# A change to a kernel

A Trainium2 kernel in raw Bass. Each change is traced through the code before it is run; then its result is given, and at the end why.

## The inputs

From the reference program:

~~~python
kernel_name = 'mk_xattn_ffn_d1_seqx_r2_35db0b'
~~~

The reference program's inputs, by name, type and shape:

~~~text
x: float32 [8, 1024, 512]
ctx_1024: float32 [8, 64, 512]
L0_xattn_ln_l_w: float32 [512]
L0_xattn_ln_l_b: float32 [512]
L0_xattn_ln_c_w: float32 [512]
L0_xattn_ln_c_b: float32 [512]
L0_xattn_Wq: float32 [512, 1024]
L0_xattn_Wkv: float32 [512, 2048]
L0_xattn_Wo: float32 [1024, 512]
L0_xattn_bo: float32 [512]
L0_ffn_clip_x: float32 [1]
L0_ffn_clip_down: float32 [1]
L0_ffn_w_gate: float32 [1408, 512]
L0_ffn_w_up: float32 [1408, 512]
L0_ffn_w_down: float32 [512, 1408]
~~~

## The kernel

This version passes the check below. Parts that the changes do not touch are left out, as marked.

~~~python
import numpy as np
import concourse.bass as bass
import concourse.mybir as mybir
from contextlib import ExitStack
fp32 = mybir.dt.float32
fp16 = mybir.dt.float16
bf16 = mybir.dt.bfloat16
i32 = mybir.dt.int32
ALU = mybir.AluOpType
ACT = mybir.ActivationFunctionType
AX = mybir.AxisListType
P = 128
NB, NTOK, D = 8, 1024, 512
SEQ, H, DH = 64, 16, 64
INNER = H * DH
FF = 1408
GT = 512
NG = NB * NTOK // GT
TT = GT // P
DC = D // P
IC = INNER // P
KT = 8
KS = SEQ // KT
FT = FF // P
NCTX = NB * SEQ
EPS = 1e-5
CLIP = 11.0
# ... lines 28 to 40 left out
UNITS = FT + DC
# ... lines 42 to 68 left out
def attention(nc, ctx, sem, keep, vectors, ctx_in, wq, wkv, wo, x_in, w_gate, w_up, w_down, kv_d, fold_d, x1_d, gate_up_q, down_q):
    sb = lambda n, s, d: ctx.enter_context(nc.sbuf_tensor(n, s, d))
    M = sb("M", [P, 2, DC, KT, P], fp16)
    kvb = sb("kvb", [P, 2, 2, IC, SEQ], fp16)
    cT = sb("cT", [P, 2, DC, NCTX], fp16)
    y = sb("y", [P, 2, D], fp32)
    y16 = sb("y16", [P, 2, 2, D], fp16)
    yT = sb("yT", [P, 2, 2, DC, GT], fp16)
    x = sb("x", [P, 4, TT, D], fp32)
    E = sb("E", [P, 2, KT, GT], fp32)
    p16 = sb("p16", [P, PSLOTS, 2, GT], fp16)
    VW = sb("VW", [P, 2, KT, D], fp16)
    esum = sb("esum", [P, GT], fp32)
    rtok = sb("rtok", [P, TT, H], fp32)
    rexp = sb("rexp", [P, TT, H, KS], fp32)
    stage = E[:, 1].rearrange("p t n -> p (t n)").bitcast(fp16).rearrange("p (k a q n) -> p k a q n", k=4, a=2, q=2)
# ... lines 85 to 92 left out
    inv = sb("ffn_row_inv", [P, 2], fp32)
    magic = keep.magic
    cx, cf = E[:, 0, 0:TT], E[:, 0, TT:KT]
# ... lines 96 to 107 stand in the diff
    vec_rows = raw[0:4 * DC, 4 * P:5 * P]
    q_parts_flat = raw[:, 5 * P:6 * P].bitcast(fp16).rearrange("p (a n) -> p a n", a=2)
    bias_rows_sb, bias_sel = rexp[0:H].rearrange("p t h s -> p (t h s)"), p16[:, :, :, :].rearrange("p k a n -> p (k a n)")[:, 2 * DC * INNER:].bitcast(fp32)[:, 0:NCTX]
# ... lines 111 to 117 left out
    SL, SB, SC, WK, WQ, WV, WO = 0, 1, 2, 4, 5, 6, 7
    sc = sb("operand_scales", [P, 2, 8], fp32)
    ccol = sb("context_cols", [P, 2, DC], fp32)
# ... lines 121 to 126 stand in the diff
    po = [ctx.enter_context(nc.psum_tensor(f"po{i}", [P, 512], fp32)) for i in range(2)]
    pd = ctx.enter_context(nc.psum_tensor("pd", [P, 512], fp32))
    x_loaded = [sem(f"x_loaded{i}") for i in range(4)]
    x1_stored = [sem(f"x1_stored{i}") for i in range(4)]
    keys_loaded, values_loaded, kv_stored = sem("keys_loaded"), sem("values_loaded"), sem("kv_stored")
    made, ld_vec, ld_c, ld_w, ld_misc = sem("const_made"), sem("ld_vec"), sem("ld_c"), [[sem(f"ld_w{k}_{c}") for c in range(DC)] for k in range(4)], sem("ld_misc")
    const_turned, step, sig = sem("const_turned"), sem("open_step"), sem("clip_exp")
    c_centred, c_turned, c_hi, c_full, c_lo = sem("c_centred"), sem("c_turned"), sem("c_hi"), sem("c_full"), sem("c_lo")
    w_hi, w_lo = [sem("wk_hi"), sem("wv_hi")], [sem("wk_lo"), sem("wv_lo")]
# ... lines 136 to 139 left out
    spread_in, spread_out, scales = sem("spread_in"), sem("spread_out"), sem("scales")
    qb_ready, qb_split = sem("qb_ready"), sem("qb_split")
    bias_rows, rows_out, bias_all, biases = sem("bias_rows"), sem("rows_out"), sem("bias_all"), sem("biases")
# ... lines 143 to 153 left out
    magic_set, f_loaded, f_step, f_known = sem("magic_set"), sem("f_loaded"), sem("f_step"), sem("f_known")
    f_scaled, f_rounded, f_spilled = sem("f_scaled"), sem("f_rounded"), sem("f_spilled")
    keep.done = dict(scores=scores, m_psum=m_psum, v_psum=v_psum, f_spilled=f_spilled, x1_stored=x1_stored, x1_seen=x1_seen)
    xg = x_in.rearrange("b (j t p) d -> (b j) p t d", j=2, p=P)
    M2 = M[:, :, :, :, :].rearrange("p a c t (w u) -> p a c t w u", w=2)
    fold_units = fold_d.rearrange("a q r t n -> a (q r t) n").rearrange("a (h k p) n -> a k p h n", h=2, p=P)
    last_p16 = yT[:, :, :, :, :].rearrange("p j a c n -> p (j a c n)").rearrange("p (t a n) -> p t a n", t=KT, a=2)
    unit_tiles = lambda u: (2 * u, 2 * u + 1) if u < FT else ()
    unit_size = lambda u: 2 * D if u < FT else FF
    fold_operand = lambda b, kind: kv16[kind][:, 0] if b == 0 else kvb[:, kind]
    scaled_before = lambda u: 2 * min(u, FT) + max(u - FT, 0)
    def probs(g, a, t):
        return last_p16[:, t, a] if g == NG - 1 else p16[:, (KT * g + t) % PSLOTS, a]
# ... lines 167 to 169 left out
        if v > 0:
            eng.wait_ge(s, v)
    def keys_folded_in(s):
# ... lines 173 to 179 stand in the diff
        return po[n % 2][:].rearrange("p (b s) -> p b s", b=NB)
    def on_sync(sp):
        def load_keys(b):
# ... lines 183 to 187 left out
        def store_kv(kind):
            sp.wait_ge(kv_hi[kind], IC)
            sp.wait_ge(kv_lo[kind], IC)
            sp.dma_start(kv_d[:, :, kind].rearrange("b p n -> p b n"),
                         kv16[kind].rearrange("p b a c s -> p b (a c s)")).then_inc(kv_stored, 16)
            sp.wait_ge(kv_stored, 16 * kind + 16)
        def load_opening():
# ... lines 195 to 199 left out
            for c in range(DC):
                sp.dma_start(wq32[:, c], wq_of[:, c]).then_inc(ld_w[1][c], 16)
            for c in range(DC):
                sp.dma_start(wk32[:, c], wkv_of[0][:, c]).then_inc(ld_w[0][c], 16)
# ... lines 204 to 206 left out
            sp.dma_start(keep.bo[:], bo.rearrange("(a n) -> a n", a=1).broadcast_to((P, D))).then_inc(ld_misc, 16)
            sp.dma_start(keep.clips[:, 0:1], clip_x.rearrange("(a n) -> a n", a=1).broadcast_to((P, 1))).then_inc(ld_misc, 16)
            sp.dma_start(keep.clips[:, 1:2], clip_down.rearrange("(a n) -> a n", a=1).broadcast_to((P, 1))).then_inc(ld_misc, 16)
            for c in range(DC):
                sp.dma_start(wv32[:, c], wkv_of[1][:, c]).then_inc(ld_w[2][c], 16)
# ... lines 212 to 214 left out
        def turn(g, t):
            sp.wait_ge(y_lo, 4 * g + t + 1)
            if t == 0:
                wait(sp, scores, 8 * (g - 1))
            sp.dma_start_transpose(yT[:, g % 2, :, :, t * P:(t + 1) * P].rearrange("p a c n -> p (a c) n"),
                                   y16[:, t % 2].rearrange("p a n -> p (a n)")).then_inc(y_turned[t % 2], 16)
# ... lines 221 to 231 left out
            for a in range(2):
                sp.dma_start(VW[:, a], fold_d[a].rearrange("q r t n -> (q r) t n")).then_inc(fold_loaded, 16)
        def load_unit(u):
# ... lines 235 to 241 stand in the diff
                    sp.dma_start(raw[:, k * D:(k + 1) * D], src).then_inc(f_loaded, 16)
            else:
                sp.dma_start(raw[:], w_down.rearrange("(c p) i -> c p i", p=P)[u - FT]).then_inc(f_loaded, 16)
# ... lines 245 to 249 left out
            else:
                sp.dma_start(down_q.rearrange("(c p) i -> c p i", p=P)[u - FT], quant[:]).then_inc(f_spilled, 16)
        def store_x1(g):
# ... lines 253 to 262 stand in the diff
            load_x(g)
        load_keys(1)
        store_kv(1)
        for s in range(STEPS):
            if 1 < s <= UNITS + 1:
                spill_unit(s - 2)
            if 1 <= s <= UNITS:
                load_unit(s - 1)
            if s + 1 < NG:
                turn(s + 1, 0)
                turn(s + 1, 1)
            if 4 <= s + 2 < NG:
                load_x(s + 2)
            if s + 1 < NG:
                turn(s + 1, 2)
                turn(s + 1, 3)
# ... lines 279 to 285 left out
            if bv is not None and bv + 1 < NB:
                load_values(bv + 1)
            if bv is not None and 1 <= bv and bv + 1 < NB:
# ... lines 289 to 291 left out
    def on_gpsimd(pool):
        do = Counter(pool, made)
        do(nc.gpsimd.memset(keep.ident32[:], 0.0))
        do(nc.gpsimd.affine_select(out=keep.ident32[:], in_=keep.ident32[:], compare_op=ALU.not_equal, fill=1.0,
                                   base=0, pattern=[[-1, P]], channel_multiplier=1))
        do(nc.gpsimd.memset(keep.head_rows[:], 1.0))
        do(nc.gpsimd.affine_select(out=keep.head_rows[:], in_=keep.head_rows[:], compare_op=ALU.is_ge, fill=0.0,
                                   base=0, pattern=[[1, P]], channel_multiplier=-KS))
        do(nc.gpsimd.affine_select(out=keep.head_rows[:], in_=keep.head_rows[:], compare_op=ALU.is_ge, fill=0.0,
                                   base=KS - 1, pattern=[[-1, P]], channel_multiplier=KS))
        nc.gpsimd.memset(magic[:, 0:1], MAGIC).then_inc(magic_set, 1)
        nc.gpsimd.memset(magic[:, 1:2], -MAGIC).then_inc(magic_set, 1)
# ... lines 304 to 308 left out
        def bias(g, t):
            pool.wait_ge(ln_y, 4 * g + t + 1)
            nc.gpsimd.tensor_tensor(x[:, g % 4, t], x[:, g % 4, t], keep.bo[:], ALU.add).then_inc(x_biased, 1)
        def add_up(g, t):
            pool.wait_ge(exps, 8 * g + t + 1)
            if t == 1:
                wait(pool, dens, g)
                nc.gpsimd.tensor_tensor(esum[:], E[:, g % 2, 0], E[:, g % 2, 1], ALU.add).then_inc(sums, 1)
# ... lines 317 to 323 stand in the diff
                                      cT[:, a, c].rearrange("p (b t s) -> p b s t", b=NB, s=KS)).then_inc(c_ordered, 1)
        pool.wait_ge(ld_misc, 48)
        for t in range(TT):
            bias(0, t)
        for s in range(NG):
            more = s + 1 < NG
            for t in range(1, KT):
# ... lines 331 to 333 left out
            if 1 <= s <= UNITS:
                round_unit(s - 1)
    def on_scalar(act):
        def high_y(g, t):
            act.wait_ge(ln_y, 4 * g + t + 1)
            wait(act, y_turned[t % 2], 32 * g + 16 * (t // 2))
            nc.scalar.activation(y16[:, t % 2, 0], y[:, t % 2], ACT.Copy).then_inc(y_hi, 1)
        def fold_key(b, u):
            act.wait_ge(m_psum, 8 * b + u + 1)
            nc.scalar.activation(M2[:, 0, u // 2, :, u % 2, :], ring[u % 4][:].rearrange("p (t u) -> p t u", t=KT),
                                 ACT.Copy, scale=mcol[:, u // 2:u // 2 + 1]).then_inc(m_hi, 1)
# ... lines 345 to 349 left out
        def fold(s, u):
            if keys_folded_in(s) is not None:
                fold_key(keys_folded_in(s), u)
            elif values_folded_in(s) is not None:
                fold_value(values_folded_in(s), u)
        def cap(g, t):
            act.wait_ge(scores, 8 * g + t + 1)
            if g % 2 == 1:
                act.wait_ge(fold_spilled[t // 2], 32 * ((g - 1) // 2) + 32)
# ... lines 359 to 366 stand in the diff
            act.wait_ge(capped, 8 * g + t + 1)
            nc.scalar.activation(E[:, g % 2, t], E[:, g % 2, t], ACT.Relu, scale=-1.0, bias=keep.bounds[:, 0:1]).then_inc(floored, 1)
        def exp(g, t):
            act.wait_ge(floored, 8 * g + t + 1)
            nc.scalar.activation(E[:, g % 2, t], E[:, g % 2, t], ACT.Exp, bias=keep.bounds[:, 1:2]).then_inc(exps, 1)
# ... lines 372 to 378 stand in the diff
            else:
                wait(act, outs, 4 * (g - 1) if t < PSLOTS - KT else 4 * g)
            nc.scalar.activation(probs(g, 0, t), E[:, g % 2, t], ACT.Copy).then_inc(prob_hi, 1)
# ... lines 382 to 386 left out
        def scale_unit(u):
            act.wait_ge(f_known, u + 1)
            for k in range(2) if u < FT else range(1):
                part = slice(k * D, (k + 1) * D) if u < FT else slice(0, FF)
                nc.scalar.activation(raw[:, part], raw[:, part], ACT.Identity, scale=inv[:, k:k + 1], bias=magic[:, 0:1]).then_inc(f_scaled, 1)
        def weight_high(kind, chunks):
            for c in chunks:
# ... lines 394 to 400 stand in the diff
            act.wait_ge(kv_ready[kind], n + 1)
            nc.scalar.activation(half_of(kind, 0, n), pair_product(n), ACT.Copy).then_inc(kv_hi[kind], 1)
        def q_high(n):
            if n == 0:
                act.wait_ge(scales, 3)
            act.wait_ge(q_turned, n + 1)
            nc.scalar.activation(keep.wqT16[:, 0, n, :], ring[n % 4][:], ACT.Copy, scale=sc[:, 0, WQ:WQ + 1]).then_inc(q_hi, 1)
        def wo_high():
# ... lines 409 to 414 stand in the diff
            nc.scalar.activation(cT[:, 0, c, :], ring[c][:], ACT.Identity, scale=ccol[:, 0, c:c + 1], bias=ccol[:, 1, c:c + 1]).then_inc(c_hi, 1)
            nc.scalar.activation(cf[:, c], ring[c][:], ACT.Identity, scale=ccol[:, 0, c:c + 1], bias=ccol[:, 1, c:c + 1]).then_inc(c_full, 1)
# ... lines 417 to 423 stand in the diff
        q_high(1)
# ... lines 425 to 446 stand in the diff
                exp(s, t)
# ... lines 448 to 460 stand in the diff
    def on_vector(dve):
        def norm_stats(g):
# ... lines 463 to 471 left out
        def norm_rstd(g):
            base = LN_STEPS * g + 2 * TT
            dve.wait_ge(ln_step, base)
            nc.vector.tensor_scalar(rv[:], mv[:, :, 1], 1.0 + EPS, EPS * EPS, ALU.mult, ALU.add).then_inc(ln_step, 1)
# ... lines 476 to 479 left out
        def norm_rows(g, t):
            wait(dve, y_lo, 4 * g + t - 1)
            nc.vector.tensor_scalar(y[:, t % 2], x[:, g % 4, t], mv[:, t, 0:1], rs[:, t:t + 1], ALU.subtract, ALU.mult).then_inc(ln_y, 1)
        def low_y(g, t):
            dve.wait_ge(y_hi, 4 * g + t + 1)
            nc.vector.tensor_tensor(y16[:, t % 2, 1], y[:, t % 2], y16[:, t % 2, 0], ALU.subtract).then_inc(y_lo, 1)
        def fold_key(b, u):
            dve.wait_ge(m_hi, 8 * b + u + 1)
            nc.vector.scalar_tensor_tensor(M2[:, 1, u // 2, :, u % 2, :], ring[u % 4][:].rearrange("p (t u) -> p t u", t=KT),
                                           mcol[:, u // 2:u // 2 + 1], M2[:, 0, u // 2, :, u % 2, :], ALU.mult, ALU.subtract).then_inc(m_lo, 1)
# ... lines 490 to 498 left out
        def invert(g):
            dve.wait_ge(dens, g + 1)
            nc.vector.reciprocal(rtok[:].rearrange("p t h -> p (t h)"), pd[:, 0:TT * H]).then_inc(rdens, 1)
            dve.wait_ge(rdens, 2 * g + 1)
            nc.vector.tensor_copy(rexp[:], rtok[:].rearrange("p t (h a) -> p t h a", a=1).broadcast_to((P, TT, H, KS))).then_inc(rdens, 1)
        def divide(g, t):
            if t == 0:
                dve.wait_ge(rden_turned, g + 1)
            dve.wait_ge(exps, 8 * g + t + 1)
            nc.vector.tensor_tensor(E[:, g % 2, t], E[:, g % 2, t], pd[:], ALU.mult).then_inc(prob, 1)
        def low(g, t):
            dve.wait_ge(prob_hi, 8 * g + t + 1)
            nc.vector.tensor_tensor(probs(g, 1, t), E[:, g % 2, t], probs(g, 0, t), ALU.subtract).then_inc(prob_lo, 1)
        def take(g, t):
# ... lines 513 to 516 left out
            nc.vector.tensor_tensor_reduce(xt, po[t % 2][:], xt, keep.out_scale[:], -3e38,
                                           ALU.add, ALU.max, row[:, 2:3]).then_inc(outs_taken, 1)
# ... lines 519 to 525 left out
        def unit_range(u):
            dve.wait_ge(f_loaded, 16 * (2 * min(u + 1, FT) + max(u + 1 - FT, 0)))
            if u < FT:
                scale = keep.row_scale[:, :, :].rearrange("p w t -> p (w t)")[:, 2 * u:2 * u + 2]
                src = raw[:, 0:2 * D].rearrange("p (t d) -> p t d", t=2)
            else:
                scale, src = keep.down_scale[:, u - FT:u - FT + 1], raw[:]
            n = 2 if u < FT else 1
            nc.vector.tensor_reduce(scale, src, AX.X, ALU.max, apply_absolute_value=True).then_inc(f_step, 1)
            dve.wait_ge(f_step, 2 * u + 1)
            nc.vector.tensor_scalar(scale, scale, 1.0 / QMAX, None, ALU.mult).then_inc(f_step, 1)
            dve.wait_ge(f_step, 2 * u + 2)
            wait(dve, f_scaled, scaled_before(u))
            nc.vector.reciprocal(inv[:, 0:n], scale).then_inc(f_known, 1)
# ... lines 540 to 543 left out
        do = Counter(dve, step)
        spreads = [0]
        def spread(k0, k1):
            for k in range(k1 - k0):
                ins = nc.vector.tensor_scalar(diag[:, k], keep.ident32[:], amax[:, k0 + k:k0 + k + 1], None, ALU.mult)
            ins.then_inc(spread_in, 1)
        def largest(k0, k1):
            n = k1 - k0
            spreads[0] += 1
            dve.wait_ge(spread_out, spreads[0])
            do(nc.vector.tensor_reduce(reach[:, k0:k1], misc[:, 0:n * P].rearrange("p (k n) -> p k n", k=n), AX.X, ALU.max))
# ... lines 555 to 561 left out
        def weight_scale(k, w32, loaded):
            for c in range(DC):
                if k != WO or c == 0:
                    dve.wait_ge(loaded[c], 16)
                nc.vector.tensor_reduce(wmax[:, k - WK, c:c + 1], w32[:, c], AX.X, ALU.max, apply_absolute_value=True).then_inc(step, 1)
# ... lines 567 to 575 stand in the diff
            k = (WK, WV)[kind]
            dve.wait_ge(w_hi[kind], c + 1)
            nc.vector.scalar_tensor_tensor(w16[kind][:, 1, c], (wk32, wv32)[kind][:, c], sc[:, 0, k:k + 1], w16[kind][:, 0, c],
                                           ALU.mult, ALU.subtract).then_inc(w_lo[kind], 1)
        def kv_low(kind, n):
            dve.wait_ge(kv_hi[kind], n + 1)
            nc.vector.tensor_tensor(half_of(kind, 1, n), pair_product(n), half_of(kind, 0, n), ALU.subtract).then_inc(kv_lo[kind], 1)
        def q_low(n):
            dve.wait_ge(q_hi, n + 1)
            nc.vector.scalar_tensor_tensor(keep.wqT16[:, 1, n, :], ring[n % 4][:], sc[:, 0, WQ:WQ + 1], keep.wqT16[:, 0, n, :],
                                           ALU.mult, ALU.subtract).then_inc(q_lo, 1)
        def wo_low(k):
            dve.wait_ge(o_hi, k + 1)
            nc.vector.scalar_tensor_tensor(keep.wo16[:, 1, 2 * k:2 * k + 2], wo32[:, 2 * k:2 * k + 2], sc[:, 0, WO:WO + 1],
                                           keep.wo16[:, 0, 2 * k:2 * k + 2], ALU.mult, ALU.subtract).then_inc(o_lo, 1)
        def vectors_known():
            do(nc.vector.memset(ones[:], 1.0))
            do(nc.vector.memset(q_parts_flat, 0.0))
            do(nc.vector.memset(keep.bounds[:, 0:1], 2 * CLIP))
            do(nc.vector.memset(keep.bounds[:, 1:2], -CLIP))
            dve.wait_ge(made, 2)
            do(nc.vector.tensor_reduce(keep.own_row[:], keep.ident32[:].rearrange("p (h s) -> p s h", s=KS), AX.X, ALU.add))
            dve.wait_ge(const_turned, 2)
            do(nc.vector.tensor_scalar(keep.head_cols[:], misc[:, 4 * DC:4 * DC + H], 1.0 / PROB_GAIN, None, ALU.mult))
            do(nc.vector.tensor_copy(cols[:].rearrange("p k c -> p (k c)"), misc[:, 0:4 * DC]))
            do(nc.vector.tensor_reduce(amax[:, 0:4], cols[:], AX.X, ALU.max, apply_absolute_value=True))
            spread(0, 4)
            largest(0, 4)
            do(nc.vector.tensor_tensor(reach[:, SC:SC + 1], reach[:, SC:SC + 1], reach[:, SC + 1:SC + 2], ALU.add))
# ... lines 605 to 607 left out
            nc.vector.tensor_scalar(ccol[:].rearrange("p k c -> p (k c)"), cols[:, 2:4, :].rearrange("p k c -> p (k c)"), sc[:, 0, SC:SC + 1],
                                    CTX_GAIN, ALU.mult, ALU.mult).then_inc(scales, 1)
        def context_norm():
# ... lines 611 to 615 left out
            do(nc.vector.tensor_scalar(cr[:, 2], cmv[:, :, 1], EPS, None, ALU.add))
# ... lines 617 to 620 left out
        def split_q_bias():
            dve.wait_ge(qb_ready, 1)
            do(nc.vector.tensor_scalar(tmp[:, 0:1], sc[:, 0, WQ:WQ + 1], sc[:, 0, SB:SB + 1], Q_BIAS_GAIN, ALU.mult, ALU.mult))
            do(nc.vector.tensor_scalar(qb[:], pd[:, 0:IC], tmp[:, 0:1], None, ALU.mult))
            rows = (slice(0, 64), slice(64, 128))
            at = (slice(0, IC * H, H + 1), slice(IC, IC * H, H + 1))
            for h in range(2):
                do(nc.vector.tensor_copy(q_parts_flat[rows[h], 0, at[h]], qb[rows[h], :]))
                nc.vector.tensor_tensor(q_parts_flat[rows[h], 1, at[h]], qb[rows[h], :], q_parts_flat[rows[h], 0, at[h]],
                                        ALU.subtract).then_inc(qb_split, 1)
        def score_scales():
            do(nc.vector.tensor_tensor(tmp[:, 1:2], sc[:, 1, WQ:WQ + 1], sc[:, 1, SC:SC + 1], ALU.mult))
            do(nc.vector.tensor_tensor(tmp[:, 1:2], tmp[:, 1:2], sc[:, 1, WK:WK + 1], ALU.mult))
            do(nc.vector.tensor_scalar(keep.score_scale[:], tmp[:, 1:2], sc[:, 1, SL:SL + 1],
# ... lines 635 to 653 stand in the diff
                                       ALU.mult, ALU.mult))
            nc.vector.reciprocal(keep.out_unscale[:], keep.out_scale[:]).then_inc(out_known, 1)
            dve.wait_ge(sig, 1)
            do(nc.vector.tensor_scalar(keep.clips[:], keep.clips[:], 1.0, None, ALU.add))
            do(nc.vector.reciprocal(keep.clips[:], keep.clips[:]))
            do(nc.vector.tensor_scalar(keep.clips[:], keep.clips[:], 1.0 / QMAX, None, ALU.mult))
# ... lines 660 to 665 stand in the diff
            dve.wait_ge(c_full, c + 1)
            nc.vector.tensor_tensor(cT[:, 1, c, :], cf[:, c], cT[:, 0, c, :], ALU.subtract).then_inc(c_lo, 1)
# ... lines 668 to 720 stand in the diff
        for s in range(NG):
# ... lines 722 to 749 stand in the diff
            if more:
                if s > 0:
                    take(s - 1, 1)
                for u in FOLD_AFTER[1]:
                    fold(s, u)
                if ahead:
                    norm_rstd(s + 2)
                if s > 0:
# ... lines 758 to 768 stand in the diff
        divide(last, 1)
        low(last, 0)
        take(last - 1, 2)
        for t in range(2, KT):
            divide(last, t)
            low(last, t - 1)
            if t == 5:
                take(last - 1, 3)
        low(last, KT - 1)
# ... lines 778 to 783 left out
    def on_tensor(pe):
        def ring_free(s, t):
            if s == 0:
                pe.wait_ge(m_lo, 4 + t + 1)
            elif keys_folded_in(s - 1) is not None:
                pe.wait_ge(m_lo, 8 * keys_folded_in(s - 1) + 4 + t + 1)
            elif values_folded_in(s - 1) is not None:
# ... lines 791 to 806 left out
        def denominators(g):
            pe.wait_ge(sums, 7 * g + 7)
            wait(pe, prob, 8 * g)
            for t in range(TT):
                ins = nc.tensor.matmul(pd[:, t * H:(t + 1) * H], esum[:, t * P:(t + 1) * P], keep.head_cols[:], start=True, stop=True)
            ins.then_inc(dens, 1)
        def turn_back(g):
            pe.wait_ge(rdens, 2 * g + 2)
            for t in range(TT):
                ins = nc.tensor.transpose(pd[:, t * P:(t + 1) * P], rexp[:, t].rearrange("p h s -> p (h s)"), keep.ident32[:])
            ins.then_inc(rden_turned, 1)
        def fold_keys(b, c):
            u = 2 * c
            kb = fold_operand(b, 0)
            if c == 0 and b > 0:
                pe.wait_ge(keys_loaded, 16 * b)
            if c >= 2:
                pe.wait_ge(m_lo, 8 * b + u - 2)
            elif b == 0:
                pe.wait_ge(kv_lo[0], IC)
                pe.wait_ge(q_lo, IC)
            else:
                pe.wait_ge(capped, 8 * (2 * b - 1) + 4 + u + 2)
            w = slice(c * P, (c + 1) * P)
            for q in range(IC):
                for n, (i, j) in enumerate(SPLITS):
                    for h in range(2):
                        at = slice(64 * h, 64 * h + 64)
                        out = ring[(u + h) % 4][:].rearrange("p (t q s) -> p t q s", t=KT, q=IC)[:, :, q, :]
                        ins = nc.tensor.matmul(out, keep.wqT16[at, i, q, w],
                                               kb[at, j, q, :].rearrange("p (t s) -> p t s", t=KT),
                                               start=(n == 0), stop=(n == 2), tile_position=(64 * h, 0))
                        if q == IC - 1 and n == 2:
                            ins.then_inc(m_psum, 1)
        def fold_values(b, k):
# ... lines 842 to 845 left out
            if k == 0 and b == 0:
                pe.wait_ge(kv_lo[1], IC)
# ... lines 848 to 852 left out
            for n, (i, j) in enumerate(SPLITS):
                for h in range(2):
                    at = slice(64 * h, 64 * h + 64)
# ... lines 856 to 868 left out
        def output(g, t, between):
            if t == 0:
                pe.wait_ge(fold_loaded, 32 * (g // 2 + 1))
            if g == 0 and t < 2:
                pe.wait_ge(kv_lo[1], IC)
            wait(pe, outs_taken, 4 * g + t - 1)
            w = slice(t * P, (t + 1) * P)
            for k in range(KT):
                if t == 0:
                    pe.wait_ge(prob_lo, 8 * g + k + 1)
                ins = split_products(nc, po[t % 2][:], probs(g, 0, k)[:, w], probs(g, 1, k)[:, w], VW[:, 0, k], VW[:, 1, k],
                                     k == 0, k == KT - 1)
                if k == 1 and t in (1, 2):
                    between(t - 1)
            ins.then_inc(outs, 1)
        spreads = [0]
        def spread(n):
            spreads[0] += 1
            pe.wait_ge(spread_in, spreads[0])
            for k in range(n):
                ins = nc.tensor.matmul(misc[:, k * P:(k + 1) * P], ones[:], diag[:, k], start=True, stop=True)
            ins.then_inc(spread_out, 1)
        def product(kind, n):
            if n >= 2:
                pe.wait_ge(kv_lo[kind], n - 1)
            elif kind == 1:
                pe.wait_ge(kv_lo[0], IC - 1 + n)
            if n == 0 and kind == 1:
                pe.wait_ge(c_ordered, 2 * DC)
            w = slice(n * P, (n + 1) * P)
            for c in range(DC):
                if n == 0:
                    pe.wait_ge(c_lo, c + 1)
                    pe.wait_ge(w_hi[kind], c + 1)
                    pe.wait_ge(w_lo[kind], c + 1)
                ins = split_products(nc, po[n % 2][:], w16[kind][:, 0, c, w], w16[kind][:, 1, c, w], (cT, cTv)[kind][:, 0, c, :], (cT, cTv)[kind][:, 1, c, :],
                                     c == 0, c == DC - 1)
            ins.then_inc(kv_ready[kind], 1)
        def project_bias(n):
            for c in range(DC):
# ... lines 909 to 925 stand in the diff
            else:
                pe.wait_ge(q_lo, n - 3)
# ... lines 928 to 931 left out
        nc.tensor.transpose(misc[:, 4 * DC:4 * DC + H], keep.head_rows[:], keep.ident32[0:H, 0:H]).then_inc(const_turned, 1)
        pe.wait_ge(ld_vec, 64)
        nc.tensor.transpose(misc[:, 0:4 * DC], vec_rows, keep.ident32[0:4 * DC, 0:4 * DC]).then_inc(const_turned, 1)
# ... lines 935 to 984 stand in the diff
                else:
                    turn_back(s)
# ... lines 987 to 994 stand in the diff
            output(NG - 1, t, lambda k: None)
    return on_sync, on_gpsimd, on_scalar, on_vector, on_tensor
def ffn(nc, ctx, sem, keep, gate_up_q, down_q, x1_d, h_d, out):
    sb = lambda n, s, d: ctx.enter_context(nc.sbuf_tensor(n, s, d))
# ... lines 999 to 1011 left out
    magic = keep.magic
# ... lines 1013 to 1032 left out
    scales_ready, magic_set, ones_set = sem("scales_ready"), sem("warm"), sem("ones_set")
# ... lines 1034 to 1050 left out
    def fetch(sp):
        sp.wait_ge(done["f_spilled"], 16 * FT)
        sp.wait_ge(done["m_psum"], 8 * NB)
        sp.wait_ge(done["v_psum"], 8 * NB)
        for k in range(2):
            sp.dma_start_transpose((wg, wu)[k], gate_up_q[k * FF:(k + 1) * FF]).then_inc(w_turned[k], 16)
        sp.wait_ge(done["scores"], KT * NG)
        for g in range(2):
            sp.dma_start(xa[g], x1_d[g]).then_inc(a_loaded[g], 16)
    do = [0]
# ... lines 1061 to 1073 left out
        do[0] = c.n
# ... lines 1075 to 1078 left out
    keep.fetch, keep.range_of_rows, keep.centre = fetch, range_of_rows, centre
    def on_sync(sp):
# ... lines 1081 to 1083 left out
        def turn_weights(k):
            sp.wait_ge(done["f_spilled"], 16 * UNITS)
            sp.dma_start_transpose(wd, down_q).then_inc(w_turned[2], 16)
        def turn(g):
            sp.wait_ge(x_rounded, g)
            wait(sp, ups, FT * (g - 1))
            for t in range(TT):
                sp.dma_start_transpose(xqT[:, g % 2, :, t * P:(t + 1) * P], xq[:, t]).then_inc(x_turned[g % 2], 16)
# ... lines 1092 to 1124 left out
    def on_gpsimd(pool):
        nc.gpsimd.memset(one[:, 9:10], 0.0).then_inc(magic_set, 1)
        pool.wait_ge(magic_set, 1)
        nc.gpsimd.partition_all_reduce(one[:, 10:11], one[:, 9:10], P, bass.bass_isa.ReduceOp.max).then_inc(magic_set, 1)
# ... lines 1129 to 1133 left out
        for q in range(NG):
            slot = (2 + q) % 4
            pool.wait_ge(r_loaded[slot], 16 * (q // 4) + 16)
            for t in range(TT):
                pool.wait_ge(down_taken, 4 * q + t + 1)
                nc.gpsimd.tensor_tensor(xa[slot][:, t], xa[slot][:, t], sg[:, t], ALU.add).then_inc(added, 1)
    def on_scalar(act):
# ... lines 1141 to 1144 left out
        act.wait_ge(magic_set, 1)
        nc.scalar.activation(one[:, 11:12], one[:, 9:10], ACT.Silu)
        for t in range(TT):
            act.wait_ge(x_turned0, t + 1)
            nc.scalar.activation(xqT[:, 0, :, t * P:(t + 1) * P], pu[t][:].rearrange("p (c n) -> p c n", c=DC),
                                 ACT.Identity, bias=magic[:, 1:2]).then_inc(x_kept0, 1)
# ... lines 1151 to 1154 left out
        for q in range(NG):
# ... lines 1156 to 1158 left out
            for m in range(FT):
                nc.scalar.activation(hb[:, slot, m], hb[:, slot, m], ACT.Identity, scale=hscale[:, m:m + 1], bias=magic[:, 0:1]).then_inc(h_scaled, 1)
    def on_vector(dve):
# ... lines 1162 to 1165 left out
        nc.vector.tensor_reduce(one[:, 0:1], far[:], AX.X, ALU.max).then_inc(range_in, 1)
# ... lines 1167 to 1170 left out
        for t in range(TT):
            nc.vector.tensor_scalar(xa[0][:, t], xa[0][:, t], rowq[:, t:t + 1], QMAX, ALU.mult, ALU.min).then_inc(x_step, 1)
            dve.wait_ge(x_step, TT + 2 * t + 1)
            nc.vector.tensor_scalar(xa[0][:, t], xa[0][:, t], -QMAX - 1.0, MAGIC, ALU.max, ALU.add).then_inc(x_step, 1)
# ... lines 1175 to 1178 left out
        def round_x(g, part):
# ... lines 1180 to 1188 left out
            if part == 2:
# ... lines 1190 to 1192 left out
                nc.vector.tensor_scalar(xq[:], xa[j], MAGIC, MAGIC, ALU.add, ALU.subtract).then_inc(x_rounded, 1)
# ... lines 1194 to 1198 left out
        def reach(g, i):
            dve.wait_ge(hs, FT * g + i + 1)
            nc.vector.tensor_reduce(hmax_g[:, i:i + 1], hb[:, HOME[g], i], AX.X, ALU.max, apply_absolute_value=True).then_inc(reaches, 1)
# ... lines 1202 to 1219 left out
        nc.vector.tensor_reduce(one[:, 1:2], hmax[:], AX.X, ALU.max).then_inc(range_in, 1)
# ... lines 1221 to 1244 left out
    def on_tensor(pe):
        def up(g, i):
            n = FT * g + i
            at = slice(i * P, (i + 1) * P)
# ... lines 1249 to 1291 left out
def program(nc, x, ctx_in, ln_l_w, ln_l_b, ln_c_w, ln_c_b, wq, wkv, wo, bo, clip_x, clip_down, w_gate, w_up, w_down, out):
    with ExitStack() as ctx:
        sb = lambda n, s, d: ctx.enter_context(nc.sbuf_tensor(n, s, d))
        keep = Kept()
        keep.ident32 = sb("ident32", [P, P], fp32)
        keep.head_cols = sb("head_cols", [P, H], fp32)
        keep.head_rows = sb("head_rows", [H, P], fp32)
        keep.own_row = sb("own_row", [P, KS], fp32)
        keep.bo = sb("bo", [P, D], fp32)
        keep.clips = sb("clips", [P, 2], fp32)
        keep.row_scale = sb("row_scale", [P, 2, FT], fp32)
        keep.score_bias = sb("score_bias", [P, NCTX // KS], fp32)
        keep.score_scale = sb("score_scale", [P, 1], fp32)
        keep.bounds = sb("score_bounds", [P, 2], fp32)
        keep.out_scale = sb("out_scale", [P, 1], fp32)
        keep.out_unscale = sb("out_unscale", [P, 1], fp32)
        keep.rows = sb("x1_rows", [P, NG * TT, 4], fp32)
        keep.down_scale = sb("down_scale", [P, DC], fp32)
        keep.magic = sb("magic", [P, 2], fp32)
        keep.rowq = sb("rowq", [P, NG * TT], fp32)
        keep.rtmp = sb("rtmp", [P, NG * TT], fp32)
        keep.rvar = sb("rvar", [P, NG * TT], fp32)
        keep.far = sb("far", [P, NG * TT], fp32)
        keep.one = sb("one", [P, 12], fp32)
        keep.w = sb("w", [P, 3, FT * D], bf16)
        halves = keep.w[:, :, :].rearrange("p k n -> p (k n)").bitcast(fp16)
        keep.wqT16 = halves[:, 0:2 * IC * D].rearrange("p (a c n) -> p a c n", a=2, c=IC)
        keep.wo16 = halves[:, 2 * IC * D:4 * IC * D].rearrange("p (a c n) -> p a c n", a=2, c=IC)
# ... lines 1320 to 1325 left out
        with ExitStack() as signals:
            sem = lambda n: signals.enter_context(nc.semaphore(n))
# ... lines 1328 to 1374 left out
~~~

## The check

Each version is built for the chip and then run in the instruction-level simulator with its race detector on. The run must end, and the outputs must be finite and agree with the reference within bounds. A version can fail by a data race, a semaphore race, a deadlock, NaN or inf, wrong values, a read of memory that it has not written, or a refusal by the build. The simulator fills memory that was never written with NaN and refuses most reads of bytes that still belong to an earlier tile. The race detector takes semaphore waits and drains, with what follows from them, as order. Queue order serves between TensorE's matmuls and transposes, except in the row-tile case below; on another engine it does not order a compute instruction's write after an earlier compute instruction's read, whatever the distance. It also counts as data races, when nothing orders them, two engines on one PSUM bank and 32-partition quadrant, reads included; two matmuls from different row tiles of one tiling mode into one bank and quadrant; and two Pool instructions in which different Q7 cores both read or both write the same 16 partitions, the cores being counted from each operand's start partition. A wait on an engine's compute instruction covers its earlier compute instructions. Most reads of SBUF or PSUM bytes last written under another tensor's name are refused, padding included.

## Change 1, to the kernel above

~~~diff
--- before.py
+++ after.py
@@ -96,12 +96,12 @@
     wide = lambda half: half.rearrange("p (c n) -> p c n", c=DC)
     wk32 = wide(M[:, :, :, :, :].rearrange("p a c t u -> p (a c t u)").bitcast(fp32))
     wq32 = wide(x[:, 2:4].rearrange("p g t d -> p (g t d)"))
-    wv32, wo32 = wide(E[:, 1].rearrange("p t n -> p (t n)")), E[:, 0]
+    wv32, wo32 = wide(E[:, 1].rearrange("p t n -> p (t n)")), E[:, 1]
     halves16 = lambda flat: flat.rearrange("p (a c n) -> p a c n", a=2, c=DC)
     parts16 = lambda flat: flat.rearrange("p (b a c s) -> p b a c s", b=NB, a=2, c=IC)
     vw_flat = VW[:, :, :, :].rearrange("p a t n -> p (a t n)")
     p_flat = p16[:, :, :, :].rearrange("p k a n -> p (k a n)")[:, 0:2 * DC * INNER]
-    w16 = [halves16(vw_flat), halves16(M[:, :, :, :, :].rearrange("p a c t u -> p (a c t u)"))]
+    w16 = [halves16(vw_flat), halves16(E[:, 0].rearrange("p t n -> p (t n)").bitcast(fp16))]
     cTv = yT[:, 1]
     kv16 = [parts16(p_flat), parts16(vw_flat)]
     diag = raw[:, 0:4 * P].rearrange("p (k n) -> p k n", k=4)
@@ -121,6 +121,7 @@
     mcol = sb("key_cols", [P, DC], fp32)
     qb = sb("q_bias", [P, IC], fp32)
     tmp = sb("scale_tmp", [P, 4], fp32)
+    warm = sb("table_warm", [P, 1], fp32)
     wmax = sb("weight_max", [P, 4, DC], fp32)
     misc = ctx.enter_context(nc.psum_tensor("misc", [P, 512], fp32))
     ring = [ctx.enter_context(nc.psum_tensor(f"ring{i}", [P, 512], fp32)) for i in range(4)]
@@ -173,7 +174,11 @@
         return (s - 1) // 2 + 1 if s >= 1 and s % 2 == 1 and s + 1 < NG else None
     def values_folded_in(s):
         return s // 2 if s % 2 == 0 and s < NG else None
-    FOLD_AFTER = ((0, 1, 2, 3), (), (4, 5, 6, 7), ())
+    def highs_beside(s, t):
+        if s == 1:
+            return ((), (), (), (0, 1), (2,), (3, 4), (5,), (6, 7))[t]
+        return (t + 2,) if s > 1 and t < 6 else ()
+    FOLD_AFTER = ((0, 1, 2, 3), (4, 5, 6, 7), (), ())
     def half_of(kind, a, n):
         return kv16[kind][:, :, a, n, :]
     def pair_product(n):
@@ -235,7 +240,7 @@
             wait(sp, f_rounded, u)
             if u == 0:
                 sp.wait_ge(out_known, 1)
-                sp.wait_ge(biases, 2)
+                sp.wait_ge(biases, 1)
             if u < FT:
                 for k, n in enumerate(unit_tiles(u)):
                     src = (w_gate, w_up)[n // FT].rearrange("(t p) d -> t p d", p=P)[n % FT]
@@ -253,10 +258,12 @@
             sp.wait_ge(x1_seen, g + 1)
             sp.dma_start(x1_d[g], x[:, g % 4]).then_inc(x1_stored[g % 4], 16)
         load_opening()
-        sp.wait_ge(c_lo, DC)
+        turn(0, 0)
+        turn(0, 1)
+        sp.wait_ge(w_lo[1], DC)
         sp.dma_start(wo32, wo.rearrange("(c p) n -> p c n", p=P)).then_inc(ld_w[3][0], 16)
-        for t in range(TT):
-            turn(0, t)
+        turn(0, 2)
+        turn(0, 3)
         store_kv(0)
         sp.wait_ge(q_lo, IC)
         for g in range(2, 4):
@@ -317,7 +324,7 @@
             else:
                 pool.wait_ge(sums, 7 * g + t - 1)
                 nc.gpsimd.tensor_tensor(esum[:], esum[:], E[:, g % 2, t], ALU.add).then_inc(sums, 1)
-        pool.wait_ge(c_lo, DC)
+        pool.wait_ge(w_lo[0], DC)
         for a in range(2):
             for c in range(DC):
                 nc.gpsimd.tensor_copy(cTv[:, a, c].rearrange("p (b s t) -> p b s t", b=NB, s=KS),
@@ -359,8 +366,8 @@
             else:
                 wait(act, prob_lo, 8 * (g - 2) + t + 1)
             k = 8 * (g // 2) + t
-            if t == 0 and g in (0, 2):
-                act.wait_ge(biases, g // 2 + 1)
+            if t == 0 and g == 0:
+                act.wait_ge(biases, 1)
             nc.scalar.activation(E[:, g % 2, t], ring[t % 4][:], ACT.Relu, scale=keep.score_scale[:],
                                  bias=keep.score_bias[:, k:k + 1]).then_inc(capped, 1)
         def floor(g, t):
@@ -372,7 +379,7 @@
         def high(g, t):
             act.wait_ge(prob, 8 * g + t + 1)
             if g == 0 and t == 0:
-                act.wait_ge(bias_rows, 2)
+                act.wait_ge(bias_rows, 1)
                 act.wait_ge(kv_stored, 16)
             if g == NG - 1:
                 act.wait_ge(scores, KT * NG)
@@ -394,7 +401,7 @@
                 if c == 0:
                     act.wait_ge(scales, (2, 4)[kind])
                 if c == 0 and kind == 1:
-                    act.wait_ge(w_lo[0], DC)
+                    act.wait_ge(c_lo, DC)
                 nc.scalar.activation(w16[kind][:, 0, c], (wk32, wv32)[kind][:, c], ACT.Copy,
                                      scale=sc[:, 0, (WK, WV)[kind]:(WK, WV)[kind] + 1]).then_inc(w_hi[kind], 1)
         def kv_high(kind, n):
@@ -409,6 +416,8 @@
             act.wait_ge(scales, 5)
             for k in range(DC):
                 nc.scalar.activation(keep.wo16[:, 0, 2 * k:2 * k + 2], wo32[:, 2 * k:2 * k + 2], ACT.Copy, scale=sc[:, 0, WO:WO + 1]).then_inc(o_hi, 1)
+        act.wait_ge(magic_set, 2)
+        nc.scalar.activation(warm[:], magic[:, 0:1], ACT.Identity)
         act.wait_ge(scales, 1)
         for c in range(DC):
             act.wait_ge(c_turned, c + 1)
@@ -417,7 +426,6 @@
         weight_high(0, range(DC))
         act.wait_ge(ld_misc, 48)
         nc.scalar.activation(keep.clips[:], keep.clips[:], ACT.Exp, scale=-1.0).then_inc(sig, 1)
-        act.wait_ge(magic_set, 2)
         kv_high(0, 0)
         kv_high(0, 1)
         q_high(0)
@@ -425,22 +433,23 @@
         for n in range(2, IC):
             kv_high(0, n)
             q_high(n)
-            if n >= 4:
-                weight_high(1, (n - 4,))
+            if 3 <= n < 7:
+                weight_high(1, (n - 3,))
+            if n in (3, 4, 6, 7):
+                high_y(0, {3: 0, 4: 1, 6: 2, 7: 3}[n])
         for n in range(IC):
             kv_high(1, n)
             if n < 4:
-                high_y(0, n)
-            if n == 3:
+                fold_key(0, 2 * n)
+                fold_key(0, 2 * n + 1)
+            if n == 5:
                 wo_high()
-        for u in range(8):
-            fold_key(0, u)
         for s in range(NG):
             more = s + 1 < NG
             for t in range(KT):
                 cap(s, t)
-                if s > 0 and t < 6:
-                    high(s - 1, t + 2)
+                for k in highs_beside(s, t):
+                    high(s - 1, k)
                 floor(s, t)
                 if more and t % 2 == 1:
                     high_y(s + 1, t // 2)
@@ -448,13 +457,13 @@
             for t in range(TT):
                 for u in FOLD_AFTER[t]:
                     fold(s, u)
-                if t == 0 and 1 <= s <= UNITS:
+                if t == 1 and 1 <= s <= UNITS:
                     scale_unit(s - 1)
                 if s == 0 and t == 1:
                     rescale(0)
                 if more and t == 1:
                     rescale(s + 1)
-                if t >= 2:
+                if t >= 2 and s > 0:
                     high(s, t - 2)
         for t in range(2, KT):
             high(NG - 1, t)
@@ -567,9 +576,9 @@
             do.n += DC
             dve.wait_ge(step, do.n)
             do(nc.vector.tensor_reduce(amax[:, k:k + 1], wmax[:, k - WK], AX.X, ALU.max))
-            spread(k, k + 1)
         def weight_known(k):
-            largest(k, k + 1)
+            if k in (WK, WO):
+                largest(k, k + 1)
             operand_scale(k, k + 1, KV_TOP if k in (WK, WV) else OPER_TOP).then_inc(scales, 1)
             dve.wait_ge(scales, {WK: 2, WQ: 3, WV: 4, WO: 5}[k])
         def weight_low(kind, c):
@@ -635,19 +644,12 @@
                                        -(DH ** -0.5) * 2.0 ** OPER_TOP / (LN_GAIN * CTX_GAIN * KEY_GAIN), ALU.mult, ALU.mult))
             do(nc.vector.tensor_scalar(tmp[:, 2:3], tmp[:, 1:2], sc[:, 1, SB:SB + 1], -(DH ** -0.5) / (Q_BIAS_GAIN * CTX_GAIN),
                                        ALU.mult, ALU.mult))
-        def bias_rows_out(k):
-            dve.wait_ge(bias_rows, k + 1)
-            at = slice(0, SEQ) if k == 0 else slice(SEQ, NCTX)
-            nc.vector.tensor_copy(bias_rows_sb[:, at], misc[0:H, at]).then_inc(rows_out, 1)
-        def score_biases(k):
-            dve.wait_ge(bias_all, k + 1)
-            b0, b1 = (0, 1) if k == 0 else (1, NB)
-            at, to = slice(SEQ * b0, SEQ * b1), slice(KT * b0, KT * b1)
-            do(nc.vector.tensor_tensor(bias_sel[:, at].rearrange("p (b t s) -> p b t s", t=KT, s=KS),
-                                       misc[:, at].rearrange("p (b t s) -> p b t s", t=KT, s=KS),
-                                       keep.own_row[:].rearrange("p (a c s) -> p a c s", a=1, c=1).broadcast_to((P, b1 - b0, KT, KS)), ALU.mult))
-            do(nc.vector.tensor_reduce(keep.score_bias[:, to], bias_sel[:, at].rearrange("p (n s) -> p n s", s=KS), AX.X, ALU.add))
-            nc.vector.tensor_scalar(keep.score_bias[:, to], keep.score_bias[:, to], tmp[:, 2:3], CLIP, ALU.mult, ALU.add).then_inc(biases, 1)
+        def score_biases():
+            dve.wait_ge(bias_all, 1)
+            do(nc.vector.tensor_tensor(bias_sel[:].rearrange("p (n s) -> p n s", s=KS), misc[:].rearrange("p (n s) -> p n s", s=KS),
+                                       keep.own_row[:].rearrange("p (a s) -> p a s", a=1).broadcast_to((P, NCTX // KS, KS)), ALU.mult))
+            do(nc.vector.tensor_reduce(keep.score_bias[:], bias_sel[:].rearrange("p (n s) -> p n s", s=KS), AX.X, ALU.add))
+            nc.vector.tensor_scalar(keep.score_bias[:], keep.score_bias[:], tmp[:, 2:3], CLIP, ALU.mult, ALU.add).then_inc(biases, 1)
         def output_scales():
             do(nc.vector.tensor_tensor(tmp[:, 3:4], sc[:, 1, WO:WO + 1], sc[:, 1, SC:SC + 1], ALU.mult))
             do(nc.vector.tensor_scalar(keep.out_scale[:], tmp[:, 3:4], sc[:, 1, WV:WV + 1], 1.0 / (PROB_GAIN * CTX_GAIN * VALUE_GAIN),
@@ -660,6 +662,7 @@
         vectors_known()
         context_norm()
         weight_scale(WK, wk32, ld_w[0])
+        spread(WK, WK + 1)
         norm_stats(0)
         weight_known(WK)
         for c in range(DC):
@@ -668,53 +671,55 @@
         for c in range(DC):
             weight_low(0, c)
         weight_scale(WQ, wq32, ld_w[1])
+        weight_scale(WV, wv32, ld_w[2])
+        spread(WQ, WV + 1)
         kv_low(0, 0)
+        largest(WQ, WV + 1)
+        weight_known(WQ)
+        weight_known(WV)
         kv_low(0, 1)
-        weight_known(WQ)
         q_low(0)
         q_low(1)
         kv_low(0, 2)
         q_low(2)
-        weight_scale(WV, wv32, ld_w[2])
-        kv_low(0, 3)
-        q_low(3)
-        weight_known(WV)
-        kv_low(0, 4)
-        q_low(4)
         norm_aggregates(0)
-        kv_low(0, 5)
-        q_low(5)
         norm_rstd(0)
-        for n in range(6, IC):
+        for n in range(3, IC):
             kv_low(0, n)
             q_low(n)
-        norm_rows(0, 0)
-        norm_rows(0, 1)
-        for c in range(DC):
-            weight_low(1, c)
-        kv_low(1, 0)
-        weight_scale(WO, wo32.rearrange("p (c k) n -> p c (k n)", c=DC), ld_w[3])
-        kv_low(1, 1)
-        kv_low(1, 2)
-        low_y(0, 0)
-        norm_rows(0, 2)
-        weight_known(WO)
-        for n in range(3, IC):
-            kv_low(1, n)
-            if n < 6:
-                low_y(0, n - 2)
             if n == 3:
+                norm_rows(0, 0)
+                norm_rows(0, 1)
+            if n == 4:
+                low_y(0, 0)
+            if n == 5:
+                low_y(0, 1)
+                norm_rows(0, 2)
+            if n == 6:
                 norm_rows(0, 3)
+                low_y(0, 2)
+            if n == 7:
+                low_y(0, 3)
             if n >= 4:
-                wo_low(n - 4)
+                weight_low(1, n - 4)
         split_q_bias()
         score_scales()
-        for u in range(8):
-            fold_key(0, u)
-            if u == 3:
-                bias_rows_out(0)
-            if u == 5:
-                score_biases(0)
+        for n in range(IC):
+            kv_low(1, n)
+            if n < 4:
+                fold_key(0, 2 * n)
+                fold_key(0, 2 * n + 1)
+            if n == 3:
+                weight_scale(WO, wo32.rearrange("p (c k) n -> p c (k n)", c=DC), ld_w[3])
+                spread(WO, WO + 1)
+            if n == 4:
+                weight_known(WO)
+            if n == 6:
+                dve.wait_ge(bias_rows, 1)
+                nc.vector.tensor_copy(bias_rows_sb, misc[0:H, :]).then_inc(rows_out, 1)
+        score_biases()
+        for k in range(DC):
+            wo_low(k)
         norm_stats(1)
         norm_aggregates(1)
         norm_rstd(1)
@@ -722,28 +727,29 @@
             more = s + 1 < NG
             ahead = s + 2 < NG
             for t in range(KT):
-                if s > 0 and t < 6:
-                    divide(s - 1, t + 2)
-                if s > 0 and t < 7:
-                    low(s - 1, t + 1)
+                for k in highs_beside(s, t):
+                    divide(s - 1, k)
+                    if k > 0:
+                        low(s - 1, k - 1)
+                if s > 0 and t == 6 + (s == 1):
+                    low(s - 1, KT - 1)
                 if more and t % 2 == 0:
                     norm_rows(s + 1, t // 2)
                 if more and t % 2 == 1:
                     low_y(s + 1, t // 2)
-                if s == 0 and t == 1:
-                    bias_rows_out(1)
-                if s == 0 and t == 3:
-                    score_biases(1)
+                if s == 1 and t == 1:
+                    invert(0)
             if s == 0:
                 output_scales()
-            if 1 <= s <= UNITS:
-                unit_range(s - 1)
             if s > 0:
                 take(s - 1, 0)
             if more:
                 for u in FOLD_AFTER[0]:
                     fold(s, u)
-            invert(s)
+            if s > 0:
+                invert(s)
+            if 1 <= s <= UNITS:
+                unit_range(s - 1)
             if ahead:
                 norm_stats(s + 2)
                 norm_aggregates(s + 2)
@@ -758,11 +764,11 @@
                     take(s - 1, 2)
                 for u in FOLD_AFTER[2]:
                     fold(s, u)
-                divide(s, 0)
                 if s > 0:
+                    divide(s, 0)
                     take(s - 1, 3)
-                divide(s, 1)
-                low(s, 0)
+                    divide(s, 1)
+                    low(s, 0)
         last = NG - 1
         take(last - 1, 1)
         divide(last, 0)
@@ -909,17 +915,16 @@
                 ins = nc.tensor.matmul(pd[:, n:n + 1], wq32[:, c, n * P:(n + 1) * P], cols[:, 1, c:c + 1], start=(c == 0), stop=(c == DC - 1))
             if n == IC - 1:
                 ins.then_inc(qb_ready, 1)
-        def bias_product(k):
-            b0, b1 = (0, 1) if k == 0 else (1, NB)
+        def bias_product():
+            pe.wait_ge(qb_split, 2)
             for n in range(IC):
                 for m, (i, j) in enumerate(SPLITS):
-                    ins = nc.tensor.matmul(misc[0:H, SEQ * b0:SEQ * b1], q_parts_flat[:, i, n * H:(n + 1) * H], kv16[0][:, b0:b1, j, n, :],
+                    ins = nc.tensor.matmul(misc[0:H, :], q_parts_flat[:, i, n * H:(n + 1) * H], kv16[0][:, :, j, n, :],
                                            start=(n == 0 and m == 0), stop=(n == IC - 1 and m == 2))
             ins.then_inc(bias_rows, 1)
-        def bias_expand(k):
-            pe.wait_ge(rows_out, k + 1)
-            at = slice(0, SEQ) if k == 0 else slice(SEQ, NCTX)
-            nc.tensor.matmul(misc[:, at], keep.head_rows[:], bias_rows_sb[:, at], start=True, stop=True).then_inc(bias_all, 1)
+        def bias_expand():
+            pe.wait_ge(rows_out, 1)
+            nc.tensor.matmul(misc[:], keep.head_rows[:], bias_rows_sb, start=True, stop=True).then_inc(bias_all, 1)
         def turn_q(n):
             if n < 4:
                 pe.wait_ge(c_full, n + 1)
@@ -935,50 +940,44 @@
         spread(4)
         for c in range(DC):
             pe.wait_ge(ld_w[1][c], 16)
-        for n in range(4):
-            project_bias(n)
+        project_bias(0)
+        project_bias(1)
         for t in range(TT):
             pe.wait_ge(c_centred, t + 1)
             for c in range(DC):
                 ins = nc.tensor.transpose(ring[c][:, t * P:(t + 1) * P], cx[:, t, c * P:(c + 1) * P], keep.ident32[:])
                 if t == TT - 1:
                     ins.then_inc(c_turned, 1)
-        project_bias(4)
+        project_bias(2)
         spread(1)
-        for n in range(5, IC):
+        for n in range(3, 7):
             project_bias(n)
         product(0, 0)
-        product(0, 1)
         turn_q(0)
         turn_q(1)
-        spread(1)
+        spread(2)
+        project_bias(7)
+        product(0, 1)
         for n in range(2, IC):
             product(0, n)
             turn_q(n)
+        for n in range(IC):
+            product(1, n)
+            if n < 4:
+                fold_keys(0, n)
             if n == 4:
                 spread(1)
-        for n in range(IC):
-            product(1, n)
-            if n == 2:
-                spread(1)
-        for c in range(2):
-            fold_keys(0, c)
-        pe.wait_ge(qb_split, 2)
-        bias_product(0)
-        for c in range(2, 3):
-            fold_keys(0, c)
-        bias_expand(0)
-        for c in range(3, DC):
-            fold_keys(0, c)
+            if n == 5:
+                bias_product()
+        bias_expand()
         for s in range(NG):
             more = s + 1 < NG
             for t in range(KT):
                 score(s, t)
-                if s == 0 and t == 1:
-                    pe.wait_ge(biases, 1)
-                    bias_product(1)
-                if s == 0 and t == 4:
-                    bias_expand(1)
+                if s == 1 and t == 0:
+                    denominators(0)
+                if s == 1 and t == 2:
+                    turn_back(0)
             def between(k):
                 if k == 0:
                     denominators(s)
@@ -987,8 +986,6 @@
             for t in range(TT):
                 if s > 0:
                     output(s - 1, t, between)
-                elif t in (1, 2):
-                    between(t - 1)
                 for u in FOLD_AFTER[t]:
                     fold(s, u)
         for t in range(TT):
~~~

### Trace

1. Hunks, in order.
- Views: `wo32` moves from `E[:, 0]` to `E[:, 1]`. `w16[1]` moves from M to `E[:, 0]`.
- A `warm` [P, 1] tile is added, 4 bytes per partition.
- `highs_beside` is new. `FOLD_AFTER` becomes (0-3), (4-7), (), ().
- `load_unit` waits for `biases` 1.
- Sync: `turn(0,0)`, `turn(0,1)`, a wait on `w_lo[1]`, the wo load, then `turn(0,2)`, `turn(0,3)`.
- Pool: the cTv copies wait for `w_lo[0]`.
- Scalar: bias waits are reduced, `weight_high(1)` waits for `c_lo`, a warm activation is added, and high_y, fold_key, wo_high and high are reordered.
- Vector: `spread` leaves `weight_scale`. WQ and WV share one spread and one `largest`. score_biases is merged, `split_q_bias` and fold_key move earlier, and WO's scale moves into the `kv_low(1, n)` loop.
- Vector, main loop: the s = 0 divides and `invert(0)` move into s = 1.
- Tensor: one `bias_product` over `misc[0:H, :]`, placed after `product(1, 5)`. `spread(1)` follows `product(1, 4)`. fold_keys are interleaved, and `denominators(0)`/`turn_back(0)` move to s = 1.

2. Does `w16[1]` fit in `E[:, 0]`, and are cx and cf dead there? `E[:, 0]` holds 8*512 = 4096 fp32, which is 8192 fp16. `halves16` needs 2*4*1024 = 8192, so it fits. cx is read by the transposes that raise `c_turned`, which Scalar waits for. cf is read by the subtract that raises `c_lo`, and `weight_high(1)` now waits `act.wait_ge(c_lo, DC)`. Closed. `cap(0, t)` later overwrites `E[:, 0]` after `scores`, which comes from PE after all `product(1, n)`.

3. Does wo land on a live wv? Both use `E[:, 1]`. Sync waits `w_lo[1]` = 4. `weight_low(1, c)` waits `w_hi[1]` and reads `wv32`, so both readers have finished. The WV range reduction precedes these on Vector. Closed.

4. Can the row turns deadlock? Vector issues norm_rows 0 and 1 at n = 3. Scalar's `high_y(0,0)` is at n = 3 and `high_y(0,1)` at n = 4. `low_y(0,0)` at n = 4 raises `y_lo` to 1, and sync turns tile 0. `high_y(0,2)` at n = 6 needs `y_turned[0]` 16, which `turn(0,0)` gives. The same holds for tile 3 and `turn(0,1)`. Sync has issued both before it blocks on `w_lo[1]`, and tile 2's turn needs nothing that waits on wo. `w_lo[1]` reaches 4 at n = 7 from `weight_high(1, 3)` at n = 6. No cycle.

5. Do the spread counts agree? Vector makes (0,4), WK, WQ+WV and WO, which is 4. Tensor makes `spread(4)`, `spread(1)`, `spread(2)` and `spread(1)`, which is 4. `largest(WQ, WV + 1)` has k0 = 5, k1 = 7, n = 2 and reads `misc[:, 0:256]`, matching `spread(2)`. WV's `weight_known` skips `largest`, as intended, and the scales run 3, 4, 5. Closed.

6. Fold keys beside products: `fold_keys(0, 0)` waits `kv_lo[0]` 8 and `q_lo` 8, both reached before Vector enters the second loop. `fold_keys(0, 2)` waits `m_lo` 2, raised at Vector's n = 0. `product(1, 2)` waits `kv_lo[1]` 1. M held wk32, whose readers ended before `w_lo[0]`, and `w16[1]` is no longer in M. Closed.

7. Misc bank users around WO. Vector, second loop:
- n = 3: `kv_low(1, 3)` brings `kv_lo[1]` to 4, then the fold_keys, `weight_scale(WO...)`, and `spread(WO, WO + 1)` brings `spread_in` to 4.
- n = 4: `kv_low(1, 4)` brings `kv_lo[1]` to 5, then `weight_known(WO)`, whose `largest` waits `spread_out` 4 and reads `misc[:, 0:128]` on all partitions.

Tensor:
- n = 4: `product(1, 4)`, then `spread(1)` writes `misc[:, 0:128]` and brings `spread_out` to 4.
- n = 5: `product(1, 5)`, then `bias_product()` writes `misc[0:H, :]`, partitions 0-15, columns 0-511.

Question: what makes `bias_product` wait for `largest`'s read?

8. Waits on Tensor after `spread(1)`. `product(1, 5)` has n >= 2, so `pe.wait_ge(kv_lo[kind], n - 1)` asks for 4. That value comes from `kv_low(1, 3)`, before the WO spread and before `largest`. The n == 0 waits do not apply. `fold_keys` is not called at n = 5. `bias_product` begins with `pe.wait_ge(qb_split, 2)`. `split_q_bias()` now stands before the second loop, so its two increments precede even `kv_low(1, 0)`. Neither wait covers an instruction at Vector's n = 4.

9. Is there an indirect order? `largest` is followed by `operand_scale(...).then_inc(scales, 1)` (5), which Scalar's `wo_high` waits for. Tensor reads no result of it before `bias_product`. `product(1, 6)` would wait `kv_lo[1]` 5, but it is issued later and `kv_low(1, 4)` itself precedes `largest`. A first cover could only be `kv_lo[1]` 6, asked by `product(1, 7)`. Both functions are printed whole, so nothing left out sits between them. In the old order `weight_known(WO)` came before `split_q_bias()`, so the `qb_split` wait covered the read; moving the split removed that.

10. The access pair is therefore a VectorE read of misc columns 0-127 and a TensorE write of misc partitions 0-15, columns 0-511, same bank and quadrant 0, with no ordering path. The Trainium skill's PSUM page says a TensorE write and a VectorE access to one bank and quadrant at once raise a collision, and asks for semaphore guarding by bank and quadrant. The twelve matmuls of `product(1, 5)` may often give `largest` time, but elapsed time is not order.

11. Remaining places. `bias_expand` waits `rows_out` 1, so the copy from misc is over before it writes. `score_biases` waits `bias_all`. At s = 1, `denominators(0)` needs `sums` 7. `invert(0)` follows at Vector t = 1, `turn_back(0)` at t = 2 waits `rdens` 2, and the divides start at t = 3. `between(0)` at s = 1 waits `prob` 8, reached at t = 7. For s = 1 `highs_beside` yields 0 through 7 on both engines, and `low(0, 7)` comes at t = 7. Stage (`E[:, 1]`) against wo32: the value fold's own waits are partly left out, so this is undecided. The warm activation waits `magic_set` 2, so its input is written. No cycle shows.

12. Weighing: no build refusal, deadlock or unwritten read appears in the printed lines. The unordered pair `largest(WO, WO + 1)` against `bias_product()` on misc exists in every schedule, since the semaphore values admit the overlap whatever the timing. The race detector is expected to report a data race on that PSUM bank.

Verdict before the run: it fails with a data race (chance of passing: 4 in 100).

### Result

The version failed with a data race.

~~~text
PsumBankConflict: PSUM bank conflict (core 0): DVE READ(misc) and the earlier PE WRITE(misc) both use PSUM bank 0, partitions 0-31, and nothing orders them: the earlier instruction is PE instruction #457 and engine DVE is only synchronized with PE instructions through #438.
Prior Instruction I-8843 :  PE Matmult out=[dt.float32@misc_set:[[512, 16], [1, 512]]] in=[dt.float16@p16_set+128:[[10240, 128], [1024, 8], [1, 64]], dt.float16@ffn_raw_set+1312:[[2816, 128], [1, 16]]] start_tensor_calc=False stop_tensor_calc=False tile_size=(128, 32) tile_position=(0, 0) 
Current Instruction I-4422 : DVE TensorReduce wait:S[spread_out]>=4 out=[dt.float32@amax_all_set+7:[[8, 128], [1, 1]]] in=[dt.float32@misc_set:[[512, 128], [128, 1], [1, 128]]] op=AluOpType.max axis=AxisListType.X  update:S[open_step]++1
~~~

## Trying a fix

Steps 7 to 10 found this fault: the `TensorReduce` waiting for `spread_out` 4 is `largest(WO, WO + 1)`, and PE instruction #457 belongs to `bias_product`. PE must wait for that read; `scales` 5, raised just after it on Vector, supplies this without moving work.

~~~diff
--- before.py
+++ after.py
@@ -918,4 +918,5 @@
         def bias_product():
             pe.wait_ge(qb_split, 2)
+            pe.wait_ge(scales, 5)
             for n in range(IC):
                 for m, (i, j) in enumerate(SPLITS):
~~~

`weight_known(WO)` raises `scales` to 5 after `largest`, so the wait covers the read of misc. Vector gets there needing only `product(1, 4)`, `fold_keys(0, 3)`, the fourth spread and the wo load, all free of `bias_product`, so no cycle appears. The count 5 is the one `wo_high` uses. The remaining risk is a second fault in the reordered main loop or the value fold's left-out waits. Chance of passing: 83 in 100.

The patched version passed the check.

The pass confirms that `scales` 5 orders the write after the read; the patched version was not run on a chip. It cures the fault and gives up the overlap of `bias_product` with the WO scale step. The forecast's "needing only" is too narrow: Vector also waits for ScalarE's `kv_hi[1]` 5 and `m_hi` 8. Neither depends on `bias_product`. The body of `operand_scale`, whose result raises `scales`, is left out; that it runs on VectorE after `largest` and adds no wait on `bias_product` is inferred from the printed call, and the pass agrees. Change 1's hunks were not tested one by one.

## Why change 1 failed

The rule is the check's bank and quadrant rule, and the Trainium skill's PSUM page states it for hardware too. Before the change, `weight_known(WO)` stood ahead of `split_q_bias()`, so the `qb_split` wait covered the read. A chip could collide. Even without a same-cycle collision, a late reduction would read bias products in partitions 0-15 as WO maxima.

The trace in hindsight. The forecast was right, and by the real cause. Steps 7 to 9 decided it: they found both of TensorE's waits too early and named the removed cover. Step 11 left `stage` against `wo32` undecided behind left-out lines. The patched version leaves those lines unchanged and passes, so the simulator reports no fault there; that settles nothing for the chip. The same pass supports the turn, spread-count and main-loop findings of steps 4, 5 and 11.

To carry over. When a block whose semaphore guards a reused PSUM bank is moved earlier on its engine, or an access of that bank is moved behind it, list the reads and writes of that bank that it used to follow. Check that the waits of the next engine to use the same bank and quadrant still cover each one, directly or through another engine.
